# A change to a kernel

A Trainium2 kernel in raw Bass. Each change is traced through the code before it is run; then its result is given, and at the end why.

## The inputs

From the reference program:

~~~python
kernel_name = 'mk_adj_preln_d1_adj_r2_c4dc38'
_drawn_inputs = setup_inputs
def setup_inputs(seed: int=0):
    np.random.seed(seed)
    _w = jnp.asarray
    def _rec_inputs():
        import jax
        import jax.numpy as jnp
        _gk = jax.random.key(seed)
        x = 7.22e-05 + 1 * jax.random.normal(jax.random.fold_in(_gk, 1), (64, 128, 128), jnp.float32)
        _w = (1.0 + jnp.arange(128, dtype=jnp.float32)) ** (-0.5)
        _w = _w / _w.mean()
        _pij = jnp.clip(0.0625 * _w[:, None] * _w[None, :], 0.0, 1.0)
        _a = jax.random.uniform(jax.random.fold_in(_gk, 2), (64, 128, 128)) < _pij
        _af = _a.astype(jnp.float32)
        adj = _af
        _nm = jnp.ones((64, 128), dtype=bool)
        nodemask = jnp.where(_nm, 1.0, 0.0).astype(jnp.float32)
        return (x, adj, nodemask)
    x, adj, nodemask = _rec_inputs()
    def _L0_gnn_setup():
        import jax, jax.numpy as jnp
        import numpy as np
        B, N, D, C, L = (64, 256, 128, 128, 5)
        EDGE_P = 0.02
        def _gru_cell(m, h, w_ih, w_hh, b_ih, b_hh):
            gi = m @ w_ih.T + b_ih
            gh = h @ w_hh.T + b_hh
            i_r, i_z, i_n = jnp.split(gi, 3, axis=-1)
            h_r, h_z, h_n = jnp.split(gh, 3, axis=-1)
            r = jax.nn.sigmoid(i_r + h_r)
            z = jax.nn.sigmoid(i_z + h_z)
            n = jnp.tanh(i_n + r * h_n)
            return (1.0 - z) * n + z * h
        key = jax.random.key(seed)
        ks = jax.random.split(key, 8)
        x = jax.random.normal(ks[0], (B, N, D), dtype=jnp.float32)
        adj = (jax.random.uniform(ks[1], (B, N, N)) < EDGE_P).astype(jnp.float32)
        mask = jnp.ones((B, N), dtype=jnp.float32)
        s = 1.0 / np.sqrt(C).astype(np.float32)
        weight = jax.random.uniform(ks[2], (L, C, C), minval=-s, maxval=s, dtype=jnp.float32)
        w_ih = jax.random.uniform(ks[3], (3 * C, C), minval=-s, maxval=s, dtype=jnp.float32)
        w_hh = jax.random.uniform(ks[4], (3 * C, C), minval=-s, maxval=s, dtype=jnp.float32)
        b_ih = jax.random.uniform(ks[5], (3 * C,), minval=-s, maxval=s, dtype=jnp.float32)
        b_hh = jax.random.uniform(ks[6], (3 * C,), minval=-s, maxval=s, dtype=jnp.float32)
        return dict(x=x, adj=adj, mask=mask, weight=weight, w_ih=w_ih, w_hh=w_hh, b_ih=b_ih, b_hh=b_hh)
    _L0_gnn_all = _L0_gnn_setup()
    _L0_gnn_in = {k: v for k, v in _L0_gnn_all.items() if k in ('weight', 'w_ih', 'w_hh', 'b_ih', 'b_hh')}
    del _L0_gnn_all
    return {'x': x, 'adj': adj, 'nodemask': nodemask, 'L0_gnn_weight': _L0_gnn_in['weight'], 'L0_gnn_w_ih': _L0_gnn_in['w_ih'], 'L0_gnn_w_hh': _L0_gnn_in['w_hh'], 'L0_gnn_b_ih': _L0_gnn_in['b_ih'], 'L0_gnn_b_hh': _L0_gnn_in['b_hh']}
def setup_inputs(seed=0):
    import zlib
    import numpy as np
    out = dict(_drawn_inputs(seed))
    spreads = {}
    factors = {}
    for name, (base, spread) in spreads.items():
        noise = np.random.default_rng([zlib.crc32(name.encode()), seed]).standard_normal(out[name].shape)
        drawn = base * np.exp(spread * noise) if base else spread * noise
        out[name] = jnp.asarray(drawn.astype(out[name].dtype))
    for name, factor in factors.items():
        out[name] = (out[name] * factor).astype(out[name].dtype)
    return out
~~~

## The kernel

This version passes the check below.

~~~python
from contextlib import ExitStack
import concourse.bass as bass
from concourse import mybir
ALU = mybir.AluOpType
ACT = mybir.ActivationFunctionType
AX = mybir.AxisListType
F32 = mybir.dt.float32
F16 = mybir.dt.float16
I32 = mybir.dt.int32
P = 128
TG = 4
TILE = TG * P
GATES = 3
CG = GATES * P
EPS = 1e-05
GROUPS = (4, 6, 6)
RING = 10
ADJ = 4
LN = 3
XSEM = 8
DIRECT = 1
STAGES = 9
EXPONENT = 0x7F800000
TOP = 2.0 ** 14
def gnn_kernel(nc, x, adj, maskT, fold_lhs, w_ihT, w_hhT, bias_ih, bias_hh, ident, out):
    B = x.shape[0]
    L = fold_lhs.shape[1]
    TILES = B // TG
    LAST = L - 1
    FIRST = GROUPS[0]
    starts = [sum(GROUPS[:g]) for g in range(len(GROUPS))]
    units = [(t, l) for t0, size in zip(starts, GROUPS) for l in range(L) for t in range(t0, t0 + size)]
    N = len(units)
    at = {u: K for K, u in enumerate(units)}
    inner = [sum(l < LAST for _, l in units[:K + 1]) for K in range(N)]
    prep = {}
    for t in reversed(range(FIRST, TILES)):
        gap = 3 if t < starts[1] + GROUPS[1] else 4
        prep[t] = min(at[t, 0] - STAGES, prep[t + 1] - gap if t + 1 < TILES else N)
    ends = {}
    for t in range(TILES):
        soon = min(at[t, LAST] + 2, N - 1) if t < TILES - 1 else N
        ends[t] = soon if t >= starts[-1] else max(soon, ends[t - 1] + 3 if t else 0)
    tile_at_stage = [{prep[t] + s: t for t in prep} for s in range(STAGES)]
    ending = {K: [t for t in ends if ends[t] == K] for K in range(N + 1)}
    x_t = x.rearrange("(t g) n d -> t n g d", g=TG)
    adj_t = adj.rearrange("(t g) i j -> t i g j", g=TG)
    out_t = out.rearrange("(t g) n d -> t n g d", g=TG)
    with ExitStack() as ctx:
        def sb(name, shape, dt=F32):
            return ctx.enter_context(nc.sbuf_tensor(name, shape, dt))
        def bank(name):
            return ctx.enter_context(nc.psum_tensor(name, [P, TILE], F32))
        def sem(name):
            return ctx.enter_context(nc.semaphore(name))
        x_all = sb("x_all", [P, TILES, TILE])
        adj_in = sb("adj_in", [P, ADJ, TILE])
        mask_sb = sb("mask_sb", [P, B])
        ident_sb = sb("ident_sb", [P, P])
        ones = sb("ones", [P, P])
        fold_in = sb("fold_in", [P, L * P])
        wih_sb = sb("wih_sb", [P, CG])
        whh_sb = sb("whh_sb", [P, CG])
        table_warm = sb("table_warm", [P, 1])
        u_hi = sb("u_hi", [P, CG], F16)
        u_lo = sb("u_lo", [P, CG], F16)
        v_hi = sb("v_hi", [P, L, CG], F16)
        v_lo = sb("v_lo", [P, L, CG], F16)
        b_ih = sb("b_ih", [P, GATES])
        b_hh = sb("b_hh", [P, GATES])
        b_sum = sb("b_sum", [P, GATES])
        b_hn = sb("b_hn", [P, 1])
        w_max = sb("w_max", [P, 3])
        w_bound = sb("w_bound", [P, 2])
        top = sb("top", [P, 1])
        power = sb("power", [P, 1], I32)
        unscale = sb("unscale", [P, 1])
        scale = sb("scale", [P, 1])
        bn = sb("bn", [P, 2, TG, 6])
        mean_var = sb("mean_var", [P, 2, TG, 2])
        var_eps = sb("var_eps", [P, 2, TG])
        eps = sb("eps", [P, TG])
        neg_half = sb("neg_half", [P, TG])
        rstd = sb("rstd", [P, 2, TG])
        shift = sb("shift", [P, 2, TG])
        h0 = sb("h0", [P, LN, TILE])
        a = sb("a", [P, RING, TILE], F16)
        h = sb("h", [P, RING, TILE])
        hp = ctx.enter_context(nc.sbuf_tensor("hp", [P, RING, 2 * TG, P], F16))
        nat = ctx.enter_context(nc.sbuf_tensor("nat", [P, RING, 2 * TG, P], F16))
        s_hi = sb("s_hi", [P, 2, TILE], F16)
        s_lo = sb("s_lo", [P, 2, TILE], F16)
        r = sb("r", [P, TILE])
        z = sb("z", [P, 2, TILE])
        rhn = sb("rhn", [P, TILE])
        zh = sb("zh", [P, 2, TILE])
        ps_r, ps_z, ps_hn = bank("ps_r"), bank("ps_z"), bank("ps_hn")
        ps_in = (bank("ps_in0"), bank("ps_in1"))
        ps_s, ps_t, ps_f = bank("ps_s"), bank("ps_t"), bank("ps_f")
        x_loaded = [sem(f"x_loaded{i}") for i in range(XSEM)]
        adj_loaded = [sem(f"adj_loaded{i}") for i in range(ADJ)]
        nat_loaded = [sem(f"nat_loaded{i}") for i in range(RING)]
        hp_loaded = [sem(f"hp_loaded{i}") for i in range(RING)]
        stored = sem("stored")
        whh_loaded, wih_loaded, fold_loaded = sem("whh_loaded"), sem("wih_loaded"), sem("fold_loaded")
        bias_loaded, mask_loaded, ident_loaded = sem("bias_loaded"), sem("mask_loaded"), sem("ident_loaded")
        consts_set, w_max_done, bound_mm, top_done = sem("consts_set"), sem("w_max_done"), sem("bound_mm"), sem("top_done")
        w_bound_done, power_done, unscale_done, scale_done = sem("w_bound_done"), sem("power_done"), sem("unscale_done"), sem("scale_done")
        bias_done, u_hi_done, u_lo_done = sem("bias_done"), sem("u_hi_done"), sem("u_lo_done")
        v_mm, v_hi_done, v_lo_done = sem("v_mm"), sem("v_hi_done"), sem("v_lo_done")
        bn_done, aggr_done, var_done, rstd_done = sem("bn_done"), sem("aggr_done"), sem("var_done"), sem("rstd_done")
        shift_done, first_ln, h0_done, a_done, t_mm = sem("shift_done"), sem("first_ln"), sem("h0_done"), sem("a_done"), sem("t_mm")
        nat_hi_init, nat_lo_init = sem("nat_hi_init"), sem("nat_lo_init")
        h_hi_init, h_lo_init, h_init = sem("h_hi_init"), sem("h_lo_init"), sem("h_init")
        s_mm, r_mm, z_mm, in_mm, f_mm = sem("s_mm"), sem("r_mm"), sem("z_mm"), sem("in_mm"), sem("f_mm")
        s_hi_done, s_lo_done = sem("s_hi_done"), sem("s_lo_done")
        r_done, z_done, n_done = sem("r_done"), sem("z_done"), sem("n_done")
        rhn_done, npre_done, zn_done, h_done = sem("rhn_done"), sem("npre_done"), sem("zn_done"), sem("h_done")
        zh_done, out_done = sem("zh_done"), sem("out_done")
        h_hi_done, h_lo_done = sem("h_hi_done"), sem("h_lo_done")
        def ps_end(t):
            return ps_t if t >= starts[-1] and t % 2 else ps_f
        def block_of(tile_ap, q):
            return tile_ap[:, q * P:(q + 1) * P]
        def h_hi(t):
            return hp[:, t % RING, 0:TG].rearrange("p g c -> p (g c)")
        def h_lo(t):
            return hp[:, t % RING, TG:2 * TG].rearrange("p g c -> p (g c)")
        def nat_hi(t):
            return nat[:, t % RING, 0:TG].rearrange("p g c -> p (g c)")
        def nat_lo(t):
            return nat[:, t % RING, TG:2 * TG].rearrange("p g c -> p (g c)")
        def pair(buffer, t):
            return buffer[:, t % RING].rearrange("p g c -> p (g c)")
        def folding(K):
            return (K + 2) // FIRST if K % FIRST == FIRST - 2 and K < LAST * FIRST else 0
        block = ctx.enter_context(nc.Block())
        @block.sync
        def _(sp):
            def load_x(t):
                if t >= XSEM:
                    sp.wait_ge(x_loaded[t % XSEM], 16 * (t // XSEM))
                sp.dma_start(x_all[:, t].rearrange("p (g d) -> p g d", g=TG), x_t[t]).then_inc(x_loaded[t % XSEM], 16)
            def load_adj(t):
                if t >= ADJ:
                    sp.wait_ge(a_done, t - ADJ + 1)
                sp.dma_start(adj_in[:, t % ADJ].rearrange("p (g d) -> p g d", g=TG), adj_t[t]).then_inc(
                    adj_loaded[t % ADJ], 16)
            def transpose_first(t):
                sp.wait_ge(nat_lo_init, t + 1)
                if t >= RING:
                    sp.wait_ge(r_mm, at[t - RING, LAST] + 1)
                sp.dma_start_transpose(hp[:, t % RING], pair(nat, t)).then_inc(hp_loaded[t % RING], 16)
            def transpose(K):
                t = units[K][0]
                sp.wait_ge(h_lo_done, inner[K])
                sp.dma_start_transpose(nat[:, t % RING], pair(hp, t)).then_inc(nat_loaded[t % RING], 16)
            def store(t):
                sp.wait_ge(out_done, t + 1)
                sp.dma_start(out_t[t], x_all[:, t].rearrange("p (g d) -> p g d", g=TG)).then_inc(stored, 16)
            load_x(0)
            sp.dma_start(fold_in[:].rearrange("p (l d) -> p l d", l=L), fold_lhs).then_inc(fold_loaded, 16)
            load_x(1)
            for t in range(2, FIRST):
                load_adj(t - 2)
                load_x(t)
            for t in range(FIRST - 2, FIRST):
                load_adj(t)
            for t in range(FIRST, XSEM):
                load_x(t)
            for t in range(DIRECT, FIRST):
                transpose_first(t)
            for K in range(1, N + 3):
                if K - 1 < N and units[K - 1][1] < LAST:
                    transpose(K - 1)
                if K in tile_at_stage[0]:
                    load_adj(tile_at_stage[0][K])
                    if tile_at_stage[0][K] + FIRST < TILES:
                        load_x(tile_at_stage[0][K] + FIRST)
                if K in tile_at_stage[6]:
                    transpose_first(tile_at_stage[6][K])
                for t in ending.get(K - 1, ()):
                    store(t)
            sp.wait_ge(stored, 16 * TILES)
        @block.tensor
        def _(pe):
            def three(ps, w_hi, w_lo, m_hi, m_lo, start, stop):
                nc.tensor.matmul(ps[:], w_hi, m_hi, start=start, stop=False)
                nc.tensor.matmul(ps[:], w_hi, m_lo, start=False, stop=False)
                return nc.tensor.matmul(ps[:], w_lo, m_hi, start=False, stop=stop)
            def h_product(K, k, ps):
                t = units[K][0]
                three(ps, block_of(u_hi, k), block_of(u_lo, k), h_hi(t), h_lo(t), True, k == 2)
            def h_products(K):
                t, l = units[K]
                if l == 0 and t < DIRECT:
                    pe.wait_ge(h_lo_init, t + 1)
                elif l == 0:
                    pe.wait_ge(hp_loaded[t % RING], 16 * (t // RING + (t % RING >= DIRECT)))
                else:
                    pe.wait_ge(h_lo_done, inner[at[t, l - 1]])
                if K:
                    pe.wait_ge(r_done, K)
                h_product(K, 0, ps_r)
                if K:
                    pe.wait_ge(z_done, K)
                h_product(K, 1, ps_z)
                if K:
                    pe.wait_ge(rhn_done, K)
                h_product(K, 2, ps_hn)
            def s_product(K, k, ps):
                t, l = units[K]
                return three(ps, block_of(v_hi[:, l], k), block_of(v_lo[:, l], k),
                             s_hi[:, K % 2], s_lo[:, K % 2], k == 2, True)
            def aggregate(K):
                t, l = units[K]
                if l == 0:
                    pe.wait_ge(nat_lo_init, t + 1)
                    pe.wait_ge(a_done, t + 1)
                else:
                    pe.wait_ge(nat_loaded[t % RING], 16 * (t // RING * LAST + l))
                if K:
                    pe.wait_ge(s_lo_done, K)
                for q in range(TG):
                    a_q = block_of(a[:, t % RING], q)
                    nc.tensor.matmul(block_of(ps_s, q), block_of(nat_hi(t), q), a_q, start=True, stop=False)
                    last = nc.tensor.matmul(block_of(ps_s, q), block_of(nat_lo(t), q), a_q, start=False, stop=True)
                last.then_inc(s_mm, 1)
            def transpose_first(t):
                if t:
                    pe.wait_ge(h0_done, t)
                    pe.wait_ge(h_init, t)
                for q in range(TG):
                    if t == 0:
                        pe.wait_ge(first_ln, q + 1)
                    last = nc.tensor.transpose(block_of(ps_t, q), block_of(h0[:, t % LN], q), ident_sb[:])
                last.then_inc(t_mm, 1)
            def transpose_last(t):
                pe.wait_ge(h_done, at[t, LAST] + 1)
                if t > starts[-1]:
                    pe.wait_ge(out_done, t - 1)
                elif t:
                    pe.wait_ge(out_done, t)
                for q in range(TG):
                    last = nc.tensor.transpose(block_of(ps_end(t), q), block_of(h[:, t % RING], q), ident_sb[:])
                last.then_inc(f_mm, 1)
            def fold(l):
                if l:
                    pe.wait_ge(v_lo_done, l)
                nc.tensor.matmul(ps_f[:, 0:CG], block_of(fold_in, l), wih_sb[:], start=True, stop=True).then_inc(v_mm, 1)
            def first():
                pe.wait_ge(consts_set, 3)
                pe.wait_ge(w_bound_done, 1)
                nc.tensor.matmul(ps_s[:, 0:2], ones[:], w_bound[:], start=True, stop=True).then_inc(bound_mm, 1)
                pe.wait_ge(ident_loaded, 16)
                transpose_first(0)
                fold(0)
                pe.wait_ge(top_done, 1)
                aggregate(0)
                pe.wait_ge(u_lo_done, 1)
                for t in range(1, DIRECT):
                    transpose_first(t)
            first()
            for K in range(N):
                h_products(K)
                pe.wait_ge(s_lo_done, K + 1)
                if K < L * FIRST and K % FIRST == 0:
                    pe.wait_ge(v_lo_done, units[K][1] + 1)
                s_product(K, 0, ps_r).then_inc(r_mm, 1)
                s_product(K, 1, ps_z).then_inc(z_mm, 1)
                if DIRECT <= K + 1 < FIRST:
                    transpose_first(K + 1)
                if K in tile_at_stage[5]:
                    transpose_first(tile_at_stage[5][K])
                if K + 1 < N:
                    for t in ending[K]:
                        transpose_last(t)
                    aggregate(K + 1)
                if K >= 2:
                    pe.wait_ge(h_done, K - 1)
                s_product(K, 2, ps_in[K % 2]).then_inc(in_mm, 1)
                if folding(K):
                    fold(folding(K))
            for K in (N - 1, N):
                for t in ending[K]:
                    transpose_last(t)
        @block.scalar
        def _(act):
            def layernorm(t, half):
                act.wait_ge(shift_done, t)
                if t >= LN:
                    act.wait_ge(nat_lo_init, t - LN + 1)
                    act.wait_ge(t_mm, t - LN + 1)
                for q in (2 * half, 2 * half + 1):
                    last = nc.scalar.activation(block_of(h0[:, t % LN], q), block_of(x_all[:, t], q), ACT.Relu,
                                                bias=shift[:, t % 2, q:q + 1], scale=rstd[:, t % 2, q:q + 1])
                if half == 1:
                    last.then_inc(h0_done, 1)
            def natural_high(t):
                if t == 0:
                    act.wait_ge(first_ln, TG)
                else:
                    act.wait_ge(h0_done, t)
                if t >= RING:
                    act.wait_ge(s_mm, at[t - RING, LAST] + 1)
                nc.scalar.activation(nat_hi(t), h0[:, t % LN], ACT.Relu).then_inc(nat_hi_init, 1)
            def transposed_high(t):
                act.wait_ge(t_mm, t + 1)
                nc.scalar.activation(h_hi(t), ps_t[:], ACT.Relu).then_inc(h_hi_init, 1)
            def transposed(t):
                act.wait_ge(t_mm, t + 1)
                if t < DIRECT:
                    act.wait_ge(h_lo_init, t + 1)
                if t >= RING:
                    act.wait_ge(f_mm, t - RING + 1)
                nc.scalar.activation(h[:, t % RING], ps_t[:], ACT.Relu).then_inc(h_init, 1)
            def s_high(K):
                act.wait_ge(s_mm, K + 1)
                nc.scalar.copy(s_hi[:, K % 2], ps_s[:]).then_inc(s_hi_done, 1)
            def gate_r(K):
                act.wait_ge(r_mm, K + 1)
                if K:
                    act.wait_ge(rhn_done, K)
                nc.scalar.activation(r[:], ps_r[:], ACT.Sigmoid, bias=b_sum[:, 0:1], scale=unscale[:, 0:1]).then_inc(r_done, 1)
            def gate_z(K):
                act.wait_ge(z_mm, K + 1)
                if K >= 2:
                    act.wait_ge(h_done, K - 1)
                nc.scalar.activation(z[:, K % 2], ps_z[:], ACT.Sigmoid, bias=b_sum[:, 1:2], scale=unscale[:, 0:1]).then_inc(z_done, 1)
            def gate_n(K):
                act.wait_ge(npre_done, K + 1)
                nc.scalar.activation(ps_in[K % 2][:], ps_in[K % 2][:], ACT.Tanh, bias=b_ih[:, 2:3],
                                     scale=unscale[:, 0:1]).then_inc(n_done, 1)
            def state_high(K):
                act.wait_ge(h_done, K + 1)
                t = units[K][0]
                nc.scalar.copy(h_hi(t), h[:, t % RING]).then_inc(h_hi_done, 1)
            def v_high(l):
                act.wait_ge(v_mm, l + 1)
                nc.scalar.activation(v_hi[:, l], ps_f[:, 0:CG], ACT.Copy, scale=scale[:, 0:1]).then_inc(v_hi_done, 1)
            def first():
                act.dma_start(whh_sb[:], w_hhT).then_inc(whh_loaded, 16)
                act.dma_start(wih_sb[:], w_ihT).then_inc(wih_loaded, 16)
                act.wait_ge(consts_set, 2)
                nc.scalar.activation(table_warm[:], eps[:, 0:1], ACT.Sigmoid)
                natural_high(0)
                transposed_high(0)
                act.wait_ge(whh_loaded, 16)
                act.wait_ge(scale_done, 1)
                nc.scalar.activation(u_hi[:], whh_sb[:], ACT.Copy, scale=scale[:, 0:1]).then_inc(u_hi_done, 1)
                s_high(0)
                v_high(0)
                transposed(0)
                layernorm(1, 0)
                layernorm(1, 1)
                natural_high(1)
                if DIRECT > 1:
                    transposed_high(1)
                act.wait_ge(bias_done, 2)
            first()
            for K in range(N):
                gate_r(K)
                gate_z(K)
                if K + 1 < N:
                    s_high(K + 1)
                if K and units[K - 1][1] < LAST:
                    state_high(K - 1)
                if K < FIRST - 2:
                    layernorm(K + 2, 0)
                gate_n(K)
                if folding(K):
                    v_high(folding(K))
                if K < FIRST - 2:
                    layernorm(K + 2, 1)
                    natural_high(K + 2)
                if K < FIRST - 1:
                    transposed(K + 1)
                if K in tile_at_stage[3]:
                    layernorm(tile_at_stage[3][K], 0)
                if K in tile_at_stage[4]:
                    layernorm(tile_at_stage[4][K], 1)
                if K in tile_at_stage[5]:
                    natural_high(tile_at_stage[5][K])
                if K in tile_at_stage[6]:
                    transposed(tile_at_stage[6][K])
        @block.vector
        def _(dve):
            def moments(t):
                dve.wait_ge(x_loaded[t % XSEM], 16 * (t // XSEM + 1))
                if t >= 2:
                    dve.wait_ge(aggr_done, t - 1)
                for q in range(TG):
                    last = nc.vector.bn_stats(bn[:, t % 2, q], block_of(x_all[:, t], q))
                last.then_inc(bn_done, 1)
            def aggregate(t):
                dve.wait_ge(bn_done, t + 1)
                if t >= 2:
                    dve.wait_ge(var_done, t - 1)
                    dve.wait_ge(shift_done, t - 2)
                for q in range(TG):
                    last = nc.vector.bn_aggr(mean_var[:, t % 2, q], bn[:, t % 2, q])
                last.then_inc(aggr_done, 1)
            def first_adjacency(t):
                dve.wait_ge(adj_loaded[t], 16)
                nc.vector.tensor_scalar(a[:, t], adj_in[:, t], 0.0, None, ALU.not_equal).then_inc(a_done, 1)
            def shift_of(t):
                dve.wait_ge(rstd_done, t + 1)
                if t >= 3:
                    dve.wait_ge(h0_done, t - 2)
                nc.vector.scalar_tensor_tensor(out=shift[:, t % 2], in0=mean_var[:, t % 2, :, 0], scalar=-1.0,
                                               in1=rstd[:, t % 2], op0=ALU.mult, op1=ALU.mult).then_inc(shift_done, 1)
            def first_layernorm():
                dve.wait_ge(rstd_done, 1)
                for q in range(TG):
                    nc.vector.tensor_scalar(block_of(h0[:, 0], q), block_of(x_all[:, 0], q), mean_var[:, 0, q, 0:1],
                                            rstd[:, 0, q:q + 1], ALU.subtract, ALU.mult).then_inc(first_ln, 1)
            def first_natural_low():
                dve.wait_ge(nat_hi_init, 1)
                nc.vector.scalar_tensor_tensor(out=nat_lo(0), in0=h0[:, 0], scalar=0.0, in1=nat_hi(0),
                                               op0=ALU.max, op1=ALU.subtract).then_inc(nat_lo_init, 1)
            def transposed_low(t):
                dve.wait_ge(h_hi_init, t + 1)
                nc.vector.scalar_tensor_tensor(out=h_lo(t), in0=ps_t[:], scalar=0.0, in1=h_hi(t),
                                               op0=ALU.max, op1=ALU.subtract).then_inc(h_lo_init, 1)
            def s_low(K):
                dve.wait_ge(s_hi_done, K + 1)
                nc.vector.tensor_tensor(s_lo[:, K % 2], ps_s[:], s_hi[:, K % 2], ALU.subtract).then_inc(s_lo_done, 1)
            def r_times_hn(K):
                dve.wait_ge(r_done, K + 1)
                nc.vector.scalar_tensor_tensor(out=rhn[:], in0=ps_hn[:], scalar=b_hn[:, 0:1], in1=r[:],
                                               op0=ALU.add, op1=ALU.mult).then_inc(rhn_done, 1)
            def n_input(K):
                dve.wait_ge(in_mm, K + 1)
                dve.wait_ge(rhn_done, K + 1)
                nc.vector.tensor_tensor(ps_in[K % 2][:], ps_in[K % 2][:], rhn[:], ALU.add).then_inc(npre_done, 1)
            def new_state(K):
                t = units[K][0]
                dve.wait_ge(n_done, K + 1)
                nc.vector.scalar_tensor_tensor(out=ps_in[K % 2][:], in0=z[:, K % 2], scalar=1.0, in1=ps_in[K % 2][:],
                                               op0=ALU.subtract, op1=ALU.mult).then_inc(zn_done, 1)
                dve.wait_ge(zh_done, K + 1)
                dve.wait_ge(zn_done, K + 1)
                nc.vector.tensor_tensor(h[:, t % RING], zh[:, K % 2], ps_in[K % 2][:], ALU.subtract).then_inc(h_done, 1)
            def final(t):
                if t == 0:
                    dve.wait_ge(mask_loaded, 16)
                dve.wait_ge(f_mm, t + 1)
                for q in range(TG):
                    x_q = block_of(x_all[:, t], q)
                    last = nc.vector.scalar_tensor_tensor(
                        out=x_q, in0=block_of(ps_end(t), q), scalar=mask_sb[:, t * TG + q:t * TG + q + 1],
                        in1=x_q, op0=ALU.mult, op1=ALU.add)
                last.then_inc(out_done, 1)
            def v_low(l):
                dve.wait_ge(v_hi_done, l + 1)
                nc.vector.scalar_tensor_tensor(out=v_lo[:, l], in0=ps_f[:, 0:CG], scalar=scale[:, 0:1], in1=v_hi[:, l],
                                               op0=ALU.mult, op1=ALU.subtract).then_inc(v_lo_done, 1)
            def weight_scale():
                dve.wait_ge(whh_loaded, 16)
                nc.vector.tensor_reduce(w_bound[:, 0:1], whh_sb[:], AX.X, ALU.max, apply_absolute_value=True)
                dve.wait_ge(wih_loaded, 16)
                nc.vector.tensor_reduce(w_max[:, 0:1], wih_sb[:], AX.X, ALU.max, apply_absolute_value=True)
                dve.wait_ge(fold_loaded, 16)
                nc.vector.tensor_reduce(w_max[:, 1:2], fold_in[:], AX.X, ALU.max,
                                        apply_absolute_value=True).then_inc(w_max_done, 1)
                dve.wait_ge(w_max_done, 1)
                nc.vector.tensor_tensor(w_bound[:, 1:2], w_max[:, 0:1], w_max[:, 1:2], ALU.mult).then_inc(w_bound_done, 1)
            def scale_from_bound():
                dve.wait_ge(bound_mm, 1)
                nc.vector.tensor_reduce(top[:], ps_s[:, 0:2], AX.X, ALU.max).then_inc(top_done, 1)
                dve.wait_ge(top_done, 1)
                nc.vector.tensor_scalar(power[:], top[:].bitcast(I32), EXPONENT, None, ALU.bitwise_and).then_inc(power_done, 1)
                dve.wait_ge(power_done, 1)
                nc.vector.tensor_scalar(unscale[:], power[:].bitcast(F32), 1.0 / TOP, 2.0 ** -100, ALU.mult,
                                        ALU.max).then_inc(unscale_done, 1)
                dve.wait_ge(unscale_done, 1)
                nc.vector.reciprocal(scale[:], unscale[:]).then_inc(scale_done, 1)
            def u_low():
                dve.wait_ge(u_hi_done, 1)
                nc.vector.scalar_tensor_tensor(out=u_lo[:], in0=whh_sb[:], scalar=scale[:, 0:1], in1=u_hi[:],
                                               op0=ALU.mult, op1=ALU.subtract).then_inc(u_lo_done, 1)
            def biases():
                dve.wait_ge(bias_loaded, 32)
                nc.vector.tensor_tensor(b_sum[:], b_ih[:], b_hh[:], ALU.add).then_inc(bias_done, 1)
                nc.vector.tensor_scalar(b_hn[:], b_hh[:, 2:3], scale[:, 0:1], None, ALU.mult).then_inc(bias_done, 1)
            def first():
                moments(0)
                aggregate(0)
                weight_scale()
                first_layernorm()
                moments(1)
                aggregate(1)
                scale_from_bound()
                first_natural_low()
                transposed_low(0)
                first_adjacency(0)
                u_low()
                s_low(0)
                shift_of(1)
                v_low(0)
                first_adjacency(1)
                dve.wait_ge(scale_done, 1)
                biases()
                moments(2)
                aggregate(2)
                if DIRECT > 1:
                    transposed_low(1)
                dve.wait_ge(bias_done, 2)
            first()
            for K in range(N):
                r_times_hn(K)
                n_input(K)
                if K + 1 < N:
                    s_low(K + 1)
                if K < FIRST - 2:
                    shift_of(K + 2)
                    first_adjacency(K + 2)
                    if K + 3 < FIRST:
                        moments(K + 3)
                        aggregate(K + 3)
                if K in tile_at_stage[0]:
                    moments(tile_at_stage[0][K])
                if K in tile_at_stage[1]:
                    aggregate(tile_at_stage[1][K])
                if K in tile_at_stage[2]:
                    shift_of(tile_at_stage[2][K])
                for t in ending[K]:
                    final(t)
                new_state(K)
                if folding(K):
                    v_low(folding(K))
            for K in (N,):
                for t in ending[K]:
                    final(t)
        @block.gpsimd
        def _(pool):
            def inverse_std(t):
                pool.wait_ge(aggr_done, t + 1)
                if t >= 2:
                    pool.wait_ge(shift_done, t - 2)
                    if t >= 3:
                        pool.wait_ge(h0_done, t - 2)
                nc.gpsimd.tensor_tensor(var_eps[:, t % 2], mean_var[:, t % 2, :, 1], eps[:], ALU.add).then_inc(var_done, 1)
                pool.wait_ge(var_done, t + 1)
                nc.gpsimd.tensor_tensor(rstd[:, t % 2], var_eps[:, t % 2], neg_half[:], ALU.pow).then_inc(rstd_done, 1)
            def natural_low(t):
                pool.wait_ge(nat_hi_init, t + 1)
                nc.gpsimd.tensor_tensor(nat_lo(t), h0[:, t % LN], nat_hi(t), ALU.subtract).then_inc(nat_lo_init, 1)
            def adjacency(t):
                pool.wait_ge(adj_loaded[t % ADJ], 16 * (t // ADJ + 1))
                if t >= RING:
                    pool.wait_ge(s_mm, at[t - RING, LAST] + 1)
                nc.gpsimd.tensor_scalar(a[:, t % RING], adj_in[:, t % ADJ], 0.0, 0.0, ALU.is_equal, ALU.is_equal).then_inc(a_done, 1)
            def kept(K):
                t, l = units[K]
                pool.wait_ge(z_done, K + 1)
                if l == 0:
                    pool.wait_ge(h_init, t + 1)
                if K >= 2:
                    pool.wait_ge(h_done, K - 1)
                nc.gpsimd.tensor_tensor(zh[:, K % 2], z[:, K % 2], h[:, t % RING], ALU.mult).then_inc(zh_done, 1)
            def state_low(K):
                t = units[K][0]
                pool.wait_ge(h_hi_done, inner[K])
                nc.gpsimd.tensor_tensor(h_lo(t), h[:, t % RING], h_hi(t), ALU.subtract).then_inc(h_lo_done, 1)
            def first():
                nc.gpsimd.memset(eps[:], EPS).then_inc(consts_set, 1)
                nc.gpsimd.memset(neg_half[:], -0.5).then_inc(consts_set, 1)
                nc.gpsimd.memset(ones[:], 1.0).then_inc(consts_set, 1)
                pool.dma_start(ident_sb[:], ident).then_inc(ident_loaded, 16)
                pool.dma_start(b_ih[:], bias_ih).then_inc(bias_loaded, 16)
                pool.dma_start(b_hh[:], bias_hh).then_inc(bias_loaded, 16)
                pool.dma_start(mask_sb[:], maskT).then_inc(mask_loaded, 16)
                pool.wait_ge(consts_set, 2)
                inverse_std(0)
                inverse_std(1)
                natural_low(1)
                inverse_std(2)
            first()
            for K in range(N):
                kept(K)
                if K < FIRST - 2:
                    natural_low(K + 2)
                if K and units[K - 1][1] < LAST:
                    state_low(K - 1)
                if K + 3 < FIRST:
                    inverse_std(K + 3)
                if K in tile_at_stage[1]:
                    inverse_std(tile_at_stage[1][K])
                if K in tile_at_stage[2]:
                    adjacency(tile_at_stage[2][K])
                if K in tile_at_stage[5]:
                    natural_low(tile_at_stage[5][K])
def kernel(x, adj, nodemask, L0_gnn_weight, L0_gnn_w_ih, L0_gnn_w_hh, L0_gnn_b_ih, L0_gnn_b_hh):
    import numpy as np
    import concourse.bacc as bacc
    from concourse.bass_utils import run_bass_kernel_spmd
    nc = bacc.Bacc("TRN2", target_bir_lowering=False, num_devices=1)
    laid_out = {
        "x": np.asarray(x),
        "adj": np.asarray(adj),
        "maskT": np.asarray(nodemask).T,
        "fold_lhs": np.asarray(L0_gnn_weight).transpose(2, 0, 1),
        "w_ihT": np.asarray(L0_gnn_w_ih).T,
        "w_hhT": np.asarray(L0_gnn_w_hh).T,
        "bias_ih": np.asarray(L0_gnn_b_ih).reshape(GATES, P).T,
        "bias_hh": np.asarray(L0_gnn_b_hh).reshape(GATES, P).T,
        "ident": np.eye(P, dtype=np.float32),
    }
    arrays, args = {}, []
    for name, a in laid_out.items():
        a = np.ascontiguousarray(a)
        arrays[f"in_{name}"] = a
        args.append(nc.dram_tensor(f"in_{name}", a.shape, mybir.dt.from_np(a.dtype), kind="ExternalInput").ap())
    out = nc.dram_tensor("out_0", np.asarray(x).shape, F32, kind="ExternalOutput").ap()
    gnn_kernel(nc, *args, out)
    r = run_bass_kernel_spmd(nc, [arrays], core_ids=[0])
    return r.results[0]["out_0"]
~~~

## The check

Each version is built for the chip and then run in the instruction-level simulator with its race detector on. The run must end, and the outputs must be finite and agree with the reference within bounds. A version can fail by a data race, a semaphore race, a deadlock, NaN or inf, wrong values, a read of memory that it has not written, or a refusal by the build. The simulator fills memory that was never written with NaN and refuses most reads of bytes that still belong to an earlier tile.

## Change 1, to the kernel above

~~~diff
--- before.py
+++ after.py
@@ -109,7 +109,7 @@
         bias_done, u_hi_done, u_lo_done = sem("bias_done"), sem("u_hi_done"), sem("u_lo_done")
         v_mm, v_hi_done, v_lo_done = sem("v_mm"), sem("v_hi_done"), sem("v_lo_done")
         bn_done, aggr_done, var_done, rstd_done = sem("bn_done"), sem("aggr_done"), sem("var_done"), sem("rstd_done")
-        shift_done, first_ln, h0_done, a_done, t_mm = sem("shift_done"), sem("first_ln"), sem("h0_done"), sem("a_done"), sem("t_mm")
+        shift_done, h0_done, a_done, t_mm = sem("shift_done"), sem("h0_done"), sem("a_done"), sem("t_mm")
         nat_hi_init, nat_lo_init = sem("nat_hi_init"), sem("nat_lo_init")
         h_hi_init, h_lo_init, h_init = sem("h_hi_init"), sem("h_lo_init"), sem("h_init")
         s_mm, r_mm, z_mm, in_mm, f_mm = sem("s_mm"), sem("r_mm"), sem("z_mm"), sem("in_mm"), sem("f_mm")
@@ -227,12 +227,10 @@
                     last = nc.tensor.matmul(block_of(ps_s, q), block_of(nat_lo(t), q), a_q, start=False, stop=True)
                 last.then_inc(s_mm, 1)
             def transpose_first(t):
+                pe.wait_ge(h0_done, 2 * t + 2)
                 if t:
-                    pe.wait_ge(h0_done, t)
                     pe.wait_ge(h_init, t)
                 for q in range(TG):
-                    if t == 0:
-                        pe.wait_ge(first_ln, q + 1)
                     last = nc.tensor.transpose(block_of(ps_t, q), block_of(h0[:, t % LN], q), ident_sb[:])
                 last.then_inc(t_mm, 1)
             def transpose_last(t):
@@ -256,19 +254,19 @@
                 transpose_first(0)
                 fold(0)
                 pe.wait_ge(top_done, 1)
-                aggregate(0)
                 pe.wait_ge(u_lo_done, 1)
-                for t in range(1, DIRECT):
-                    transpose_first(t)
             first()
             for K in range(N):
                 h_products(K)
+                if K == 0:
+                    transpose_first(1)
+                    aggregate(0)
                 pe.wait_ge(s_lo_done, K + 1)
                 if K < L * FIRST and K % FIRST == 0:
                     pe.wait_ge(v_lo_done, units[K][1] + 1)
                 s_product(K, 0, ps_r).then_inc(r_mm, 1)
                 s_product(K, 1, ps_z).then_inc(z_mm, 1)
-                if DIRECT <= K + 1 < FIRST:
+                if 2 <= K + 1 < FIRST:
                     transpose_first(K + 1)
                 if K in tile_at_stage[5]:
                     transpose_first(tile_at_stage[5][K])
@@ -287,20 +285,16 @@
         @block.scalar
         def _(act):
             def layernorm(t, half):
-                act.wait_ge(shift_done, t)
+                act.wait_ge(shift_done, t + 1)
                 if t >= LN:
                     act.wait_ge(nat_lo_init, t - LN + 1)
                     act.wait_ge(t_mm, t - LN + 1)
                 for q in (2 * half, 2 * half + 1):
                     last = nc.scalar.activation(block_of(h0[:, t % LN], q), block_of(x_all[:, t], q), ACT.Relu,
                                                 bias=shift[:, t % 2, q:q + 1], scale=rstd[:, t % 2, q:q + 1])
-                if half == 1:
-                    last.then_inc(h0_done, 1)
+                last.then_inc(h0_done, 1)
             def natural_high(t):
-                if t == 0:
-                    act.wait_ge(first_ln, TG)
-                else:
-                    act.wait_ge(h0_done, t)
+                act.wait_ge(h0_done, 2 * t + 2)
                 if t >= RING:
                     act.wait_ge(s_mm, at[t - RING, LAST] + 1)
                 nc.scalar.activation(nat_hi(t), h0[:, t % LN], ACT.Relu).then_inc(nat_hi_init, 1)
@@ -343,17 +337,19 @@
                 act.dma_start(wih_sb[:], w_ihT).then_inc(wih_loaded, 16)
                 act.wait_ge(consts_set, 2)
                 nc.scalar.activation(table_warm[:], eps[:, 0:1], ACT.Sigmoid)
-                natural_high(0)
+                layernorm(0, 0)
+                layernorm(0, 1)
                 transposed_high(0)
                 act.wait_ge(whh_loaded, 16)
                 act.wait_ge(scale_done, 1)
                 nc.scalar.activation(u_hi[:], whh_sb[:], ACT.Copy, scale=scale[:, 0:1]).then_inc(u_hi_done, 1)
-                s_high(0)
-                v_high(0)
-                transposed(0)
+                natural_high(0)
                 layernorm(1, 0)
                 layernorm(1, 1)
+                v_high(0)
                 natural_high(1)
+                s_high(0)
+                transposed(0)
                 if DIRECT > 1:
                     transposed_high(1)
                 act.wait_ge(bias_done, 2)
@@ -396,7 +392,7 @@
                 dve.wait_ge(bn_done, t + 1)
                 if t >= 2:
                     dve.wait_ge(var_done, t - 1)
-                    dve.wait_ge(shift_done, t - 2)
+                    dve.wait_ge(shift_done, t - 1)
                 for q in range(TG):
                     last = nc.vector.bn_aggr(mean_var[:, t % 2, q], bn[:, t % 2, q])
                 last.then_inc(aggr_done, 1)
@@ -405,19 +401,10 @@
                 nc.vector.tensor_scalar(a[:, t], adj_in[:, t], 0.0, None, ALU.not_equal).then_inc(a_done, 1)
             def shift_of(t):
                 dve.wait_ge(rstd_done, t + 1)
-                if t >= 3:
-                    dve.wait_ge(h0_done, t - 2)
+                if t >= 2:
+                    dve.wait_ge(h0_done, 2 * (t - 1))
                 nc.vector.scalar_tensor_tensor(out=shift[:, t % 2], in0=mean_var[:, t % 2, :, 0], scalar=-1.0,
                                                in1=rstd[:, t % 2], op0=ALU.mult, op1=ALU.mult).then_inc(shift_done, 1)
-            def first_layernorm():
-                dve.wait_ge(rstd_done, 1)
-                for q in range(TG):
-                    nc.vector.tensor_scalar(block_of(h0[:, 0], q), block_of(x_all[:, 0], q), mean_var[:, 0, q, 0:1],
-                                            rstd[:, 0, q:q + 1], ALU.subtract, ALU.mult).then_inc(first_ln, 1)
-            def first_natural_low():
-                dve.wait_ge(nat_hi_init, 1)
-                nc.vector.scalar_tensor_tensor(out=nat_lo(0), in0=h0[:, 0], scalar=0.0, in1=nat_hi(0),
-                                               op0=ALU.max, op1=ALU.subtract).then_inc(nat_lo_init, 1)
             def transposed_low(t):
                 dve.wait_ge(h_hi_init, t + 1)
                 nc.vector.scalar_tensor_tensor(out=h_lo(t), in0=ps_t[:], scalar=0.0, in1=h_hi(t),
@@ -487,22 +474,22 @@
                 moments(0)
                 aggregate(0)
                 weight_scale()
-                first_layernorm()
+                shift_of(0)
                 moments(1)
                 aggregate(1)
                 scale_from_bound()
-                first_natural_low()
                 transposed_low(0)
+                u_low()
+                shift_of(1)
                 first_adjacency(0)
-                u_low()
+                moments(2)
+                aggregate(2)
+                v_low(0)
                 s_low(0)
-                shift_of(1)
-                v_low(0)
                 first_adjacency(1)
+                shift_of(2)
                 dve.wait_ge(scale_done, 1)
                 biases()
-                moments(2)
-                aggregate(2)
                 if DIRECT > 1:
                     transposed_low(1)
                 dve.wait_ge(bias_done, 2)
@@ -512,12 +499,13 @@
                 n_input(K)
                 if K + 1 < N:
                     s_low(K + 1)
+                if K == 0:
+                    moments(3)
+                    aggregate(3)
                 if K < FIRST - 2:
-                    shift_of(K + 2)
                     first_adjacency(K + 2)
-                    if K + 3 < FIRST:
-                        moments(K + 3)
-                        aggregate(K + 3)
+                    if K:
+                        shift_of(K + 2)
                 if K in tile_at_stage[0]:
                     moments(tile_at_stage[0][K])
                 if K in tile_at_stage[1]:
@@ -537,9 +525,8 @@
             def inverse_std(t):
                 pool.wait_ge(aggr_done, t + 1)
                 if t >= 2:
-                    pool.wait_ge(shift_done, t - 2)
-                    if t >= 3:
-                        pool.wait_ge(h0_done, t - 2)
+                    pool.wait_ge(shift_done, t - 1)
+                    pool.wait_ge(h0_done, 2 * (t - 1))
                 nc.gpsimd.tensor_tensor(var_eps[:, t % 2], mean_var[:, t % 2, :, 1], eps[:], ALU.add).then_inc(var_done, 1)
                 pool.wait_ge(var_done, t + 1)
                 nc.gpsimd.tensor_tensor(rstd[:, t % 2], var_eps[:, t % 2], neg_half[:], ALU.pow).then_inc(rstd_done, 1)
@@ -574,8 +561,9 @@
                 pool.wait_ge(consts_set, 2)
                 inverse_std(0)
                 inverse_std(1)
+                natural_low(0)
+                inverse_std(2)
                 natural_low(1)
-                inverse_std(2)
             first()
             for K in range(N):
                 kept(K)
~~~

### Trace

1. The diff, in its order.
- Semaphores: `first_ln` is dropped from the declaration.
- PE `transpose_first`: waits `h0_done >= 2t+2`. `h_init >= t` stays for t > 0, and the per-block `first_ln` waits go. Touches `h0`, `ps_t`, `t_mm`.
- PE `first()`: `aggregate(0)` and the empty `DIRECT` loop are removed.
- PE loop: at K = 0, after `h_products(0)`, `transpose_first(1)` and then `aggregate(0)`. The later call starts at K+1 = 2. Touches `ps_t`, `ps_s`, `s_mm`.
- ACT `layernorm`: waits `shift_done >= t+1` and increments `h0_done` once per half. `natural_high` waits `2t+2`.
- ACT `first()`: `layernorm(0, *)` is added. `natural_high(0)`, `v_high(0)`, `s_high(0)` and `transposed(0)` are reordered.
- DVE `aggregate` and `shift_of`: new thresholds. `first_layernorm` and `first_natural_low` are removed.
- DVE `first()` and loop: `shift_of(0)` is added, the order changes, `moments(3)` and `aggregate(3)` move to K = 0, and `shift_of(2)` moves to the prologue.
- Pool `inverse_std`: new thresholds. Pool `first()`: `natural_low(0)` is added and `inverse_std(2)` precedes `natural_low(1)`.

2. Removed name. Is `first_ln` still used anywhere? Its uses were in `transpose_first`, `natural_high` and `first_layernorm`, and all three are gone. No name error.

3. Count of `h0_done`. ACT alone increments it: 2 after tile 0, 4 after tile 1, 2t+2 after tile t. `transpose_first(t)` and `natural_high(t)` wait for exactly that. `shift_of(t)` overwrites `shift[:, t % 2]`, last read by `layernorm(t-2, 1)`, whose count is 2(t-1). `inverse_std(t)` overwrites the `rstd` slot with the same last reader and the same threshold. All consistent.

4. Count of `shift_done`. Tile 0 now increments it, so tile t gives t+1. `layernorm(t)` waits t+1. `aggregate(t)` overwrites the `mean_var` slot of t-2, read by `shift_of(t-2)`, count t-1; the Pool read is covered by `var_done >= t-1`. Closed by `dve.wait_ge(shift_done, t - 1)`.

5. Does `layernorm(0)` read `x_all[:, 0]` before it has landed? `moments(0)` waits `x_loaded[0] >= 16`. The chain `bn_done` 1, `aggr_done` 1, `rstd_done` 1, `shift_done` 1 then reaches ACT. The read is ordered after the load.

6. `natural_low(0)` on Pool computes `h0 - nat_hi`. `h0[:, 0]` is now non-negative because ACT applied `Relu`, so the dropped max is not needed. The operands are all in SBUF, legal for Pool. It waits `nat_hi_init >= 1`, which follows `h0_done >= 2`.

7. First trip by hand, from the start.
- DVE: `moments(0)`, `aggregate(0)`, `weight_scale()` (`w_bound_done` = 1), `shift_of(0)` after Pool's `rstd_done` = 1, giving `shift_done` = 1. Then `moments(1)` and `aggregate(1)`.
- PE: `bound_mm` = 1, then `transpose_first(0)` waits `h0_done >= 2`.
- ACT: `layernorm(0,0)` and `layernorm(0,1)` give `h0_done` = 2.
- PE: `t_mm` = 1, `fold(0)` gives `v_mm` = 1, and `top_done` arrives from DVE `scale_from_bound()`.
- ACT: `transposed_high(0)` gives `h_hi_init` = 1. After `scale_done`, `u_hi_done` = 1, then `natural_high(0)` gives `nat_hi_init` = 1.
- DVE: `transposed_low(0)` gives `h_lo_init` = 1, then `u_low()` gives `u_lo_done` = 1.
PE therefore leaves `first()` and enters K = 0.

8. Middle of the prologue. Pool has `rstd_done` = 2 after `inverse_std(1)`, so `shift_of(1)` gives `shift_done` = 2. ACT runs `layernorm(1, *)`, giving `h0_done` = 4, then `v_high(0)` (`v_mm` is already 1), then `natural_high(1)`. DVE runs `first_adjacency(0)`, `moments(2)`, `aggregate(2)` (needs `shift_done >= 1` and `var_done >= 1`, both met) and `v_low(0)`. DVE then reaches `s_low(0)`, which waits `s_hi_done >= 1`.

9. PE at K = 0. `h_products(0)` waits `h_lo_init >= 1`, met, and issues nine matmuls into `ps_r`, `ps_z`, `ps_hn`. Next is `transpose_first(1)`:
`pe.wait_ge(h0_done, 2 * t + 2)` needs 4, met.
`pe.wait_ge(h_init, t)` needs `h_init >= 1`. Who supplies it?

10. `h_init` is incremented only by ACT `transposed(t)`. In `first()` the order is now `natural_high(1)`, `s_high(0)`, `transposed(0)`. `s_high(0)` opens with `act.wait_ge(s_mm, K + 1)`, so it needs `s_mm >= 1`.

11. `s_mm` is incremented only at the end of PE `aggregate`. The first such call is now `aggregate(0)`, placed after `transpose_first(1)` in the `if K == 0:` body. Could another PE aggregate come first? `first()` no longer has one, and `aggregate(K + 1)` stands later in the same trip. None does.

12. The cycle: PE holds at `h_init >= 1` with `s_mm` = 0. ACT holds at `s_mm >= 1` with `transposed(0)` behind it. A blocking wait stops its engine's own program from advancing, and the Trainium skill's PSUM page calls the ScalarE queue strict FIFO; the TensorE page lets only LDWEIGHTS be pulled ahead, with matmuls in program order. So `transposed(0)` cannot pass `s_high(0)`, nor `aggregate(0)` pass the transpose. DVE then stands at `s_low(0)`, and Pool, after its prologue, stands in `kept(0)` on `z_done >= 1`. Nothing else can raise either semaphore.

13. Might a race be met before this? `ps_t` for tile 0 is read by `transposed_high(0)` and then, after `h_hi_init`, by `transposed_low(0)`; its next writer is the blocked transpose. `ps_s` holds the bound result, read by the reduce under `top_done`, which PE waits for before anything further. `ps_f` is written by `fold(0)`, read by ACT after `v_mm` and by DVE after `v_hi_done`. No unordered pair appears in the part that runs.

14. Later places, briefly. `transpose_first(2)` and `(3)` come at K = 1 and 2, paired with ACT's `transposed(K + 1)` at K = 1 and 2. `aggregate(3)` needs `shift_done >= 2`, and `shift_of(3)` follows at K = 1. In the steady part, tile 4 needs `shift_done >= 5` in `layernorm(4)`, supplied by `shift_of(4)`. The last tile, 15, needs `h0_done >= 32`, supplied by 16 tiles times 2. Those counts balance but are never reached.

15. Weighing: the renumbered semaphores are consistent and the tile 0 arithmetic holds. The one fault is the circular wait between `transpose_first(1)` ahead of `aggregate(0)` on PE and `s_high(0)` ahead of `transposed(0)` on ACT. It depends on no timing, so it is expected on every schedule. The forecast is a deadlock at K = 0, before any output is stored.

Verdict before the run: it deadlocks (chance of passing: 2 in 100).

### Result

The version deadlocked.

~~~text
DeadlockException: Deadlock detected!
simulate(): machine quiescent with 16 timeline(s) still parked — deadlock:
  Core 0: ACT waits for PE, PE waits for ACT.
  Core 0: ACT is stuck at I-3274 (TensorCopy, kernel.py:313): s_mm (Sem166) is 0 and must be >= 1. PE I-341 (Matmult, kernel.py:227) would add 1, but comes 12 instructions after I-328, where PE is stuck; 79 more instructions would add to it.
  Core 0: PE is stuck at I-328 (Matmult, kernel.py:234): h_init (Sem165) is 0 and must be >= 1. ACT I-3277 (Activation, kernel.py:310) would add 1, but comes 2 instructions after I-3274, where ACT is stuck; 15 more instructions would add to it.
  Core 0: SP is stuck at I-68 (DmaTransposeAnt, kernel.py:153): nat_lo_init (Sem162) is 2 and must be >= 3.
~~~

## Trying a fix

Step 12 found this cycle: ACT's `TensorCopy` is `s_high(0)`, held with `s_mm` 0, while PE's `Matmult` is the first transpose of `transpose_first(1)`, held with `h_init` 0. The needed `transposed(0)` is ACT's I-3277, two instructions behind I-3274.

~~~diff
--- before.py
+++ after.py
@@ -349,6 +349,6 @@
                 v_high(0)
                 natural_high(1)
+                transposed(0)
                 s_high(0)
-                transposed(0)
                 if DIRECT > 1:
                     transposed_high(1)
~~~

`transposed(0)` needs only `t_mm` 1 and `h_lo_init` 1, both supplied without `s_mm`, so `h_init` reaches 1 and PE passes through `transpose_first(1)` to `aggregate(0)`. Its ACT read of `ps_t` precedes that overwrite, and the DVE read is covered by `h_lo_init`. Every count stays unchanged. The remaining risk is an unmet wait or race in the reordered prologue or at K = 0 to 3; tracing `shift_done`, `h0_done` and `nat_lo_init` there finds none. Chance of passing: 91 in 100.

The patched version passed the check.

The pass confirms that moving `transposed(0)` ahead of `s_high(0)` is enough to cure the cycle in the simulator, and that the reordered prologue and the renumbered thresholds hold there; the patched version was not run on a chip. PE's new order stays. Given up is only ACT's chance to run `s_high(0)` before `transposed(0)`. By the code, `aggregate(0)` before `transpose_first(1)` on PE would also break the cycle; no run tested that.

## Why change 1 failed

The deciding rule comes from the code: each engine's program stops at its own wait, and each wait's only possible first supplier lay behind the other. The passing kernel had the same ACT order, `s_high(0)` before `transposed(0)`. It was protected because `aggregate(0)` sat in PE's `first()`, ahead of any transpose that waits on `h_init`. A chip would hang too: the Trainium skill's page on debugging hangs names an unsatisfiable set of semaphore waits as a cause.

The trace in hindsight. The forecast was right, and steps 9 to 12 decided it. Two side remarks are false. Step 1 says that `moments(3)` and `aggregate(3)` move to K = 0; they already ran there, since `K + 3 < FIRST` held only at K = 0, and they only move earlier within that trip. Step 13 says the bound result is protected by `top_done`, "which PE waits for before anything further"; PE first runs `transpose_first(0)` and `fold(0)`, and waits for `top_done` after them. Those two write `ps_t` and `ps_f`, so `ps_s` is still safe. The patched version leaves the `h0_done` and `shift_done` thresholds alone, so the counts of steps 3, 4 and 14 pass in the simulator.

To carry over. When calls are reordered on even one engine, list for each moved call the semaphores it waits on and the one it raises. Then check that the waits do not close a cycle. Here PE's supplier of `s_mm` stood behind its wait on `h_init`, and ACT's supplier of `h_init` stood behind its wait on `s_mm`. Either order alone is harmless: the passing kernel has the second and the patched version has the first.
